# A change to a kernel

A Trainium2 kernel in raw Bass. Each change is traced through the code before it is run; then its result is given, and at the end why.

## The inputs

From the reference program:

~~~python
kernel_name = 'mk_gnn_preln_d2_gnn_r8_deb6c0'
~~~

The reference program's inputs, by name, type and shape:

~~~text
x: float32 [6250, 256]
src: int32 [200000]
dst: int32 [200000]
edge_weight: float32 [200000]
L0_gnn_theta_w: float32 [256, 256]
L0_gnn_theta_b: float32 [256]
L0_gnn_phi_w: float32 [256, 256]
L0_gnn_phi_b: float32 [256]
L1_gnn_W1: float32 [256, 256]
L1_gnn_b1: float32 [256]
L1_gnn_W2: float32 [256, 256]
L1_gnn_b2: float32 [256]
L1_gnn_eps: float32 [1]
L1_gnn_offset: float32 [256]
L1_gnn_scale: float32 [256]
~~~

## The kernel

This version passes the check below. Parts that the changes do not touch are left out, as marked.

~~~python
import concourse.bass as bass
from concourse import mybir
from contextlib import ExitStack
F32 = mybir.dt.float32
I32 = mybir.dt.int32
BF16 = mybir.dt.bfloat16
ALU = mybir.AluOpType
ACT = mybir.ActivationFunctionType
AX = mybir.AxisListType
P = 128
HALF = 16
BATCH = 4
SLOTS = 4
ITER_STEPS = 2 * HALF
ITER_BATCHES = ITER_STEPS // BATCH
PEEL = 2
GROUP = 7
TABLES = BATCH
# ... lines 19 to 21 left out
def two_gnn_layers(nc, x, src, dst, edge_weight, theta_w, theta_b, phi_w, phi_b,
                   w1, b1, w2, b2, eps, offset, scale, out):
    N, D = x.shape
    E = src.shape[0]
    KH = D // P
    NB = -(-N // P)
    NFULL, NREST = N // P, N % P
    CP = -(-E // (P * ITER_STEPS)) * ITER_STEPS
    ITERS = CP // ITER_STEPS
    NHALF = CP // HALF
    GROUPS = NB // GROUP
# ... lines 33 to 37 left out
    table_hw = nc.dram_tensor("table_hw", [NB * P, D], F32).ap()
    states = nc.dram_tensor("states", [P * CP + NB * P, D], F32).ap()
    edge_rows = states[0:P * CP, :].rearrange("(p k) d -> p k d", p=P)
    ROWS = NB * P + P
    sums = nc.dram_tensor("sums", [TABLES * ROWS, D], F32).ap()
    ctx = ExitStack()
    with ctx:
        def sb(name, shape, dt=F32):
            return ctx.enter_context(nc.sbuf_tensor(name, shape, dt))
        def sem(name):
            return ctx.enter_context(nc.semaphore(name))
        x_sb = sb("x_sb", [P, NB, D])
        a_sb = sb("a_sb", [P, NB, D])
# ... lines 51 to 53 left out
        sring = sb("sring", [P, SLOTS * BATCH, D])
        rows_n = sb("rows_n", [P, GROUP, D])
# ... lines 56 to 65 left out
        pairs = pair_rows[:, :].rearrange("p (a s q) -> p a s q", a=2, s=BATCH)
# ... lines 67 to 69 left out
        ident = sb("ident", [P, P])
# ... lines 71 to 77 left out
        wb_t = sb("wb_t", [P, KH, D])
        wa_t = sb("wa_t", [P, KH, D])
        w1_sb = sb("w1_sb", [P, KH, D])
# ... lines 81 to 85 left out
        scale_rows = sb("scale_rows", [P, D])
        eps1 = sb("eps1", [P, 1])
        ln = sb("ln", [P, NB, 2])
# ... lines 89 to 103 left out
        has = sb("has", [P, NB])
        rows_in = gring[:, 0:GROUP, :]
        rows_t = gring[:, 7:7 + GROUP, :]
        rows_u = sring[:, 0:GROUP, :]
        rows_h = sring[:, 7:7 + GROUP, :]
        bank = [ctx.enter_context(nc.psum_tensor(f"bank{n}", [P, 512], F32)) for n in range(8)]
        hist_ps = bank[0][:, 0:NB]
# ... lines 111 to 116 stand in the diff
        table_row = sb("table_row", [P, HALF])
        spare_f = sb("spare_f", [P, 1])
        before_me = sb("before_me", [P, P])
        twins = sb("twins", [P, 2, BATCH])
        shift = sb("shift", [P, BATCH])
        pair_waste = sb("pair_waste", [P, 2, BATCH, P], BF16)
        target = sb("target", [P, SLOTS, BATCH], I32)
        window = sb("window", [P, P])
        window_t = sb("window_t", [P, P])
        first_chunk = sb("first_chunk", [P, GROUP], I32)
# ... lines 127 to 136 stand in the diff
        edges_loaded, rows_loaded, mats_loaded = sem("edges_loaded"), sem("rows_loaded"), sem("mats_loaded")
# ... lines 138 to 143 left out
        p_turned, p_copied, p_product, p_evac = (sem(f"p_{n}") for n in ("turned", "copied", "product", "evac"))
        rows_stored = [sem(f"rows_stored{b}") for b in range(GROUP)]
        STORED = 16 * GROUPS
# ... lines 147 to 155 left out
        zeroed, zero_stored = sem("zeroed"), sem("zero_stored")
        start_gathered, start_ready, pairs_ready = sem("start_gathered"), sem("start_ready"), sem("pairs_ready")
# ... lines 158 to 164 stand in the diff
        own_made = sem("own_made")
        own_stored = [sem(f"own_stored{b}") for b in range(GROUP)]
        sums_loaded = [sem(f"sums_loaded{b}") for b in range(GROUP)]
        halved = sem("halved")
# ... lines 169 to 177 left out
        n_index = sem("n_index")
        n_gathered = [sem(f"n_gathered{b}") for b in range(GROUP)]
        n_comb, n_relu, n_x, n_stat, n_root, n_inverse, n_ln, n_norm, n_turned, n_copied, n_product, n_evac = (
# ... lines 181 to 186 stand in the diff
                step(t, t % GROUP, t // GROUP)
            with eng.Fori(PEEL, GROUPS) as g:
                for b in range(GROUP):
                    step(g * GROUP + b, b, g)
            for t in range(NB, NB + lag):
                step(t, t % GROUP, t // GROUP)
        def uses(g, b, back):
            return g - 1 if b < back else g
        def live(t, back):
            return not isinstance(t, int) or 0 <= t - back < NB
        def later(t, n):
            return not isinstance(t, int) or t >= n
        def at(t, back):
            return t - back
        def blk(tile, t):
            if isinstance(t, int):
                return tile[:, t, :]
            return tile[:, bass.ds(t, 1), :].rearrange("p a d -> p (a d)")
        def col(tile, t, n=None):
            if n is None:
                return tile[:, t:t + 1] if isinstance(t, int) else tile[:, bass.ds(t, 1)]
            if isinstance(t, int):
                return tile[:, t, n:n + 1]
            return tile[:, bass.ds(t, 1), n:n + 1].rearrange("p a d -> p (a d)")
        @block.sync
        def _(sp):
# ... lines 213 to 217 left out
            for g in range(1, GROUPS):
                hi = min(g * GROUP + GROUP, NFULL)
                sp.dma_start(x_sb[:, g * GROUP:hi, :], x_blocks[:, g * GROUP:hi, :]).then_inc(x_loaded, 16)
            sp.dma_start(x_sb[0:NREST, NFULL, :], x[NFULL * P:N, :]).then_inc(x_loaded, 16)
            def store_b(t, b, g):
# ... lines 223 to 228 stand in the diff
                    k = (i * ITER_BATCHES + b) * BATCH
# ... lines 230 to 244 stand in the diff
                for b in range(ITER_BATCHES):
                    r = b % SLOTS
                    n = i * ITER_BATCHES + b
                    if not first or b >= SLOTS:
                        sp.wait_ge(start_ready, n - SLOTS + 1)
                    sp.dma_start(gring[:, r * BATCH:(r + 1) * BATCH, :],
                                 edge_rows[:, bass.ds(n * BATCH, BATCH), :]).then_inc(streamed[r], 16)
            stream(0, True)
            with sp.Fori(1, ITERS) as i:
# ... lines 254 to 277 stand in the diff
        def _(pool):
# ... lines 279 to 299 left out
            pool.affine_select(out=before_me[:, :], in_=before_me[:, :], compare_op=ALU.is_gt, fill=0.0,
                               base=0, pattern=[[-1, P]], channel_multiplier=1).then_inc(const_made, 1)
# ... lines 302 to 314 stand in the diff
                    if not first or b >= SLOTS:
                        pool.wait_ge(folded[0], (i * ITER_BATCHES + b - SLOTS + 1) * BATCH)
# ... lines 317 to 332 left out
            pool.indirect_dma_start(rows_h[:, 0, :], None, states,
                                    bass.IndirectOffsetOnAxis(ap=fix_i[:, 0:1], axis=0)).then_inc(fix_gathered, 16)
            pool.wait_ge(fix_made, 1)
# ... lines 336 to 364 stand in the diff
                                    bass.IndirectOffsetOnAxis(ap=start_dst[:, :], axis=0)).then_inc(start_gathered, 16)
            for b in range(GROUP):
                pool.wait_ge(own_stored[b], 16 * GROUPS)
# ... lines 368 to 374 stand in the diff
                            pool.wait_ge(scattered[s], 16 * n)
                        pool.sem_inc(table_free, 1)
                        pool.indirect_dma_start(
                            sums, bass.IndirectOffsetOnAxis(ap=target[:, b % SLOTS, s:s + 1], axis=0),
                            message[:, b % SLOTS * BATCH + s, :], None, compute_op=ALU.add).then_inc(scattered[s], 16)
# ... lines 380 to 390 stand in the diff
            for tile, array in ((dst_i, dst), (src_sb, src), (w_f, edge_weight)):
                act.dma_start(tile[0:PFULL, 0:CP], array[0:PFULL * CP].rearrange("(p k) -> p k", k=CP))\
# ... lines 393 to 402 left out
            act.dma_start(w1_sb[:, :, :], w1.rearrange("(k p) d -> p k d", p=P)).then_inc(mats_loaded, 16)
            act.dma_start(w2_sb[:, :, :], w2.rearrange("(k p) d -> p k d", p=P)).then_inc(mats_loaded, 16)
            def root(stat, done, t, b, layer):
# ... lines 406 to 411 stand in the diff
                    if later(u, GROUP):
                        act.wait_ge(p_turned, u - GROUP + 1)
                    act.activation(rows_u[:, c, :], blk(x_sb, u), ACT.Relu, bias=col(ln, u, 1), scale=col(ln, u, 0))\
# ... lines 415 to 430 stand in the diff
                    if not (first and h == 0):
                        act.wait_ge(folded[0], u * HALF)
# ... lines 433 to 453 left out
            act.activation(idx_chunk[:, 0, :], src_sb[:, 0:HALF], ACT.Copy).then_inc(idx_ready, 1)
            iteration0(0, True)
# ... lines 456 to 493 stand in the diff
                    flags[:, bass.ds(u, 1), 3, :].rearrange("p a s -> p (a s)")
                now = src_sb[:, bass.ds(u * HALF, HALF)]
                act.activation(flag_chunk1[:, h, 0:2], f, ACT.Copy)
                act.activation(flag_chunk1[:, h, START], k, ACT.Copy, bias=1.0, scale=-1.0)
                act.activation(flag_chunk1[:, h, SRC], now, ACT.Copy)
# ... lines 499 to 512 stand in the diff
                act.wait_ge(window_turned, i + 1)
                act.activation(window_t[:, :], turned_ps, ACT.Copy).then_inc(window_copied, 1)
            def iteration1(i, first):
                for b in range(ITER_BATCHES):
# ... lines 517 to 523 left out
                    for s in range(BATCH):
                        k = (b * BATCH + s) % HALF
# ... lines 526 to 566 stand in the diff
            for m in range(2):
# ... lines 568 to 574 left out
            def turn(bank_ap, rows, done):
                for k in range(KH):
                    last = pe.transpose(bank_ap[:, k * P:(k + 1) * P], rows[:, k * P:(k + 1) * P], ident[:, :])
                last.then_inc(done, 1)
            def product(bank_ap, rows_turned, weights, done, bias=()):
                for k in range(KH):
                    last = pe.matmul(bank_ap, rows_turned[:, k * P:(k + 1) * P], weights[:, k, :],
                                     start=(k == 0), stop=(k == KH - 1 and not bias))
                for n, row in enumerate(bias):
                    last = pe.matmul(bank_ap, ones[0:1, :], row, start=False, stop=(n == len(bias) - 1))
# ... lines 585 to 603 stand in the diff
                    pe.wait_ge(s_copied, i)
                else:
                    pe.wait_ge(p_copied, NB)
# ... lines 607 to 635 left out
            for k in range(KH):
                last = pe.transpose(mm[0][:, k * P:(k + 1) * P], carry_t[:, k, 0:P], ident[:, :])
# ... lines 638 to 657 stand in the diff
                pe.wait_ge(window_copied, i + 1)
# ... lines 659 to 702 stand in the diff
            def chain(instruction):
# ... lines 704 to 748 left out
            def statistics(rows, stat, t, b):
                dve.sem_inc(dve_waited, 1)
                dve.bn_stats(bn[:, b, :], rows).then_inc(stat, 1)
                dve.wait_ge(stat, 2 * t + 1)
                dve.sem_inc(dve_waited, 1)
                dve.bn_aggr(mv[:, b, :], bn[:, b, :]).then_inc(stat, 1)
            def factors(root, inverse, done, t, b):
                dve.wait_ge(root, t + 1)
                dve.reciprocal(col(ln, t, 0), std[:, b:b + 1]).then_inc(inverse, 1)
                dve.wait_ge(inverse, t + 1)
# ... lines 759 to 764 stand in the diff
                    if isinstance(t, int):
# ... lines 766 to 777 stand in the diff
                    r, h = b % SLOTS, b * BATCH // HALF
                    n = i * ITER_BATCHES + b
# ... lines 780 to 786 left out
                    for s in range(BATCH):
# ... lines 788 to 795 left out
                        last = dve.tensor_scalar(onehot[:, b % 2, s, P:P + NB], iota_f[:, 0:NB],
                                                 flag_chunk[:, h, 1, k:k + 1], None, ALU.is_equal)
# ... lines 798 to 803 stand in the diff
# ... lines 804 to 825 left out
            for k in range(KH):
                last = dve.tensor_tensor_scan(carry_t[:, k, 1:P + 1], gate_rows[:, :],
# ... lines 828 to 831 left out
# ... lines 832 to 859 stand in the diff
                    n = i * ITER_BATCHES + b
                    if b * BATCH % HALF == 0:
# ... lines 862 to 870 stand in the diff
                            dve.wait_ge(folded[1], n * BATCH + s)
# ... lines 872 to 922 stand in the diff
# ... lines 923 to 936 left out
~~~

## The check

Each version is built for the chip and then run in the instruction-level simulator with its race detector on. The run must end, and the outputs must be finite and agree with the reference within bounds. A version can fail by a data race, a semaphore race, a deadlock, NaN or inf, wrong values, a read of memory that it has not written, or a refusal by the build. The simulator fills memory that was never written with NaN and refuses most reads of bytes that still belong to an earlier tile. The race detector takes semaphore waits and drains, with what follows from them, as order. Queue order serves between TensorE's matmuls and transposes, except in the row-tile case below; on another engine it does not order a compute instruction's write after an earlier compute instruction's read, whatever the distance. It also counts as data races, when nothing orders them, two engines on one PSUM bank and 32-partition quadrant, reads included; two matmuls from different row tiles of one tiling mode into one bank and quadrant; and two Pool instructions in which different Q7 cores both read or both write the same 16 partitions, the cores being counted from each operand's start partition. A wait on an engine's compute instruction covers its earlier compute instructions. Most reads of SBUF or PSUM bytes last written under another tensor's name are refused, padding included.

## Change 1, to the kernel above

~~~diff
--- before.py
+++ after.py
@@ -111,6 +111,7 @@
         tp = [bank[1][:, 0:D], bank[2][:, 0:D]]
         mm = [bank[3][:, 0:D], bank[4][:, 0:D]]
         message = a_sb[:, 0:SLOTS * BATCH, :]
+        sources = a_sb[:, SLOTS * BATCH:SLOTS * BATCH + 4, :].rearrange("p (a s) (t q) -> p a (s t) q", a=2, q=P)
         block_sums = a_sb[:, 0:GROUP * TABLES, :].rearrange("p (b r) d -> p b r d", r=TABLES)
         flag_chunk1 = sb("flag_chunk1", [P, 2, 6, HALF])
         KEEP, WEIGHT, START, SRC, SPARE, TARGET = range(6)
@@ -127,10 +128,9 @@
         first_edge = sb("first_edge", [P, NB], I32)
         spare_edge = sb("spare_edge", [P, NB])
         node_i = sb("node_i", [P, NB], I32)
-        src_rows = [bank[0], bank[3]]
+        spread_ps = [bank[0], bank[3]]
         turned_ps = bank[0][:, 0:P]
-        def combined(s):
-            return bank[1 + s % 2][:, 0:D]
+        combined = [bank[1], bank[2]]
         def started(r, s):
             return bank[4 + 2 * r + s // 2][:, (s % 2) * D:(s % 2 + 1) * D]
         x0_loaded, x_loaded, theta_loaded = sem("x0_loaded"), sem("x_loaded"), sem("theta_loaded")
@@ -158,7 +158,7 @@
         window_ready, window_turned, window_copied = sem("window_ready"), sem("window_turned"), sem("window_copied")
         src_spread, combined_ready, message_ready = sem("src_spread"), sem("combined_ready"), sem("message_ready")
         target_ready, table_free = sem("target_ready"), sem("table_free")
-        message_read, shift_made = sem("message_read"), sem("shift_made")
+        sources_copied, shift_made = sem("sources_copied"), sem("shift_made")
         streamed = [sem(f"streamed{r}") for r in range(SLOTS)]
         scattered = [sem(f"scattered{r}") for r in range(TABLES)]
         hw_scattered = [sem(f"hw_scattered{b}") for b in range(GROUP)]
@@ -181,6 +181,7 @@
             [sem(f"n{l}_{n}") for l in range(2)] for n in
             ("comb", "relu", "x", "stat", "root", "inverse", "ln", "norm", "turned", "copied", "product", "evac"))
         n_scaled, n_out = sem("n1_scaled"), sem("n1_out")
+        zero_rows = rows_n[:, 0:TABLES, :]
         block = ctx.enter_context(nc.Block())
         def over_blocks(eng, step, lag):
             for t in range(PEEL * GROUP):
@@ -223,6 +224,9 @@
                 sp.wait_ge(p_evac, t + 1)
                 sp.dma_start(table_b[bass.ds(t * P, P), :], rows_n[:, b, :]).then_inc(rows_stored[b], 16)
             over_blocks(sp, store_b, 0)
+            tables = sums.rearrange("(r t p) d -> p r t d", r=TABLES, p=P)
+            sp.wait_ge(zeroed, 1)
+            sp.dma_start(tables[:, :, NB, :], zero_rows).then_inc(zero_stored, 16)
             with sp.Fori(0, ITERS) as i:
                 for b in range(ITER_BATCHES):
                     r = b % SLOTS
@@ -230,15 +234,19 @@
                     sp.wait_ge(folded[0], k + BATCH)
                     sp.dma_start(edge_rows[:, bass.ds(k, BATCH), :],
                                  sring[:, r * BATCH:(r + 1) * BATCH, :]).then_inc(stored[r], 16)
+                    if b == 2:
+                        sp.dma_start(tables[:, 1:TABLES, bass.ds(i, 1), :].rearrange("p r a d -> p (r a) d"),
+                                     zero_rows[:, 1:TABLES]).then_inc(zero_stored, 16)
+                    if b == 6:
+                        sp.dma_start(states[bass.ds(i * P + P * CP, P), :], zero_rows[:, 0]).then_inc(zero_stored, 16)
             def store_hw(t, b, g):
-                if live(t, 0):
-                    sp.wait_ge(n_evac[0], t + 1)
-                    sp.dma_start(table_hw[bass.ds(t * P, P), :], rows_n[:, b, :]).then_inc(rows_stored[b], 16)
-                if live(t, 1):
-                    u, c = at(t, 1), (b - 1) % GROUP
+                if live(t, 7):
+                    u, c = at(t, 7), (b - 7) % GROUP
+                    sp.wait_ge(n_evac[0], u + 1)
+                    sp.dma_start(table_hw[bass.ds(u * P, P), :], rows_n[:, c, :]).then_inc(rows_stored[c], 16)
                     sp.wait_ge(own_made, u + 1)
                     sp.dma_start(sums[bass.ds(u * P, P), :], blk(a_sb, u)).then_inc(own_stored[c], 16)
-            over_blocks(sp, store_hw, 1)
+            over_blocks(sp, store_hw, 7)
             for b in range(GROUP):
                 sp.wait_ge(hw_scattered[b], 16 * GROUPS)
             def stream(i, first):
@@ -254,24 +262,19 @@
                 stream(i, False)
             for r in range(TABLES):
                 sp.wait_ge(scattered[r], 16 * CP // TABLES)
-            tables = sums.rearrange("(r t p) d -> p r t d", r=TABLES, p=P)
-            def load_sums(t, b, later_ones):
-                if later_ones:
-                    sp.wait_ge(n_comb[1], t - GROUP + 1)
-                at_t = tables[:, :, t, :] if isinstance(t, int) else \
-                    tables[:, :, bass.ds(t, 1), :].rearrange("p r a d -> p (r a) d")
-                sp.dma_start(block_sums[:, b], at_t).then_inc(sums_loaded[b], 16)
-            for b in range(GROUP):
-                load_sums(b, b, False)
-            def store_out(t, b, rows=P):
-                sp.wait_ge(n_out, t + 1)
-                sp.dma_start(out[bass.ds(t * P, rows), :], rows_h[0:rows, b, :]).then_inc(rows_stored[b], 16)
-            with sp.Fori(0, GROUPS - 1) as g:
-                for b in range(GROUP):
-                    load_sums((g + 1) * GROUP + b, b, True)
-                    store_out(g * GROUP + b, b)
-            for t in range(NB - GROUP, NB):
-                store_out(t, t % GROUP, P if t < NFULL else NREST)
+            def nodes1(t, b, g):
+                if live(t, 0):
+                    if later(t, GROUP):
+                        sp.wait_ge(n_turned[1], t - GROUP + 1)
+                    at_t = tables[:, :, t, :] if isinstance(t, int) else \
+                        tables[:, :, bass.ds(t, 1), :].rearrange("p r a d -> p (r a) d")
+                    sp.dma_start(block_sums[:, b], at_t).then_inc(sums_loaded[b], 16)
+                if live(t, 8):
+                    u, c = at(t, 8), (b - 8) % GROUP
+                    rows = NREST if isinstance(u, int) and u == NFULL else P
+                    sp.wait_ge(n_out, u + 1)
+                    sp.dma_start(out[bass.ds(u * P, rows), :], rows_h[0:rows, c, :]).then_inc(rows_stored[c], 16)
+            over_blocks(sp, nodes1, 8)
             for b in range(GROUP):
                 sp.wait_ge(rows_stored[b], 3 * STORED)
         @block.gpsimd
@@ -302,13 +305,6 @@
             for s in range(HALF):
                 last = pool.memset(table_row[:, s:s + 1], float(s % TABLES * ROWS))
             last.then_inc(const_made, 1)
-            pool.memset(a_sb[:, :, :], 0.0).then_inc(zeroed, 1)
-            pool.wait_ge(zeroed, 1)
-            for first_row, k in [(r * ROWS, NB) for r in range(1, TABLES)] + [(r * ROWS + NB * P, 1) for r in range(TABLES)]:
-                pool.dma_start(sums[first_row:first_row + P * k, :].rearrange("(p k) d -> p (k d)", k=k),
-                               a_sb[:, 0:k, :].rearrange("p k d -> p (k d)")).then_inc(zero_stored, 16)
-            pool.dma_start(states[P * CP:P * CP + P * NB, :].rearrange("(p k) d -> p (k d)", k=NB),
-                           a_sb[:, :, :].rearrange("p k d -> p (k d)")).then_inc(zero_stored, 16)
             def gather_edges(i, first):
                 for b in range(ITER_BATCHES):
                     r, h = b % SLOTS, b * BATCH // HALF
@@ -336,29 +332,29 @@
             pool.indirect_dma_start(states, bass.IndirectOffsetOnAxis(ap=fix_i[:, 0:1], axis=0),
                                     rows_h[:, 1, :], None).then_inc(fix_stored, 16)
             pool.wait_ge(fix_stored, 16)
-            pool.wait_ge(zero_stored, 16 * 2 * TABLES)
+            pool.wait_ge(zero_stored, 16 * (2 * ITERS + 1))
             pool.wait_ge(last_ready, 1)
             def nodes0(t, b, g):
                 if live(t, 0):
                     if later(t, GROUP):
                         pool.wait_ge(n_comb[0], t - GROUP + 1)
                     pool.tensor_copy(last_chunk[:, b:b + 1], col(last_i, t)).then_inc(n_index, 1)
-                if live(t, 5):
-                    u, c = at(t, 5), (b - 5) % GROUP
-                    if later(u, GROUP):
-                        pool.wait_ge(hw_scattered[c], 16 * uses(g, b, 5))
+                if live(t, 7):
+                    u, c = at(t, 7), (b - 7) % GROUP
+                    if later(u, GROUP):
+                        pool.wait_ge(hw_scattered[c], 16 * uses(g, b, 7))
                     pool.tensor_copy(first_chunk[:, c:c + 1], col(first_edge, u)).then_inc(n_index, 1)
                     pool.wait_ge(n_evac[0], u + 1)
-                pool.wait_ge(n_index, (t + 1 if live(t, 0) else NB) + (t - 4 if live(t, 5) else 0))
+                pool.wait_ge(n_index, (t + 1 if live(t, 0) else NB) + (t - 6 if live(t, 7) else 0))
                 pool.sem_inc(waited, 1)
                 if live(t, 0):
                     pool.indirect_dma_start(rows_in[:, b, :], None, states,
                                             bass.IndirectOffsetOnAxis(ap=last_chunk[:, b:b + 1], axis=0))\
                         .then_inc(n_gathered[b], 16)
-                if live(t, 5):
+                if live(t, 7):
                     pool.indirect_dma_start(states, bass.IndirectOffsetOnAxis(ap=first_chunk[:, c:c + 1], axis=0),
                                             rows_n[:, c, :], None).then_inc(hw_scattered[c], 16)
-            over_blocks(pool, nodes0, 5)
+            over_blocks(pool, nodes0, 7)
             for b in range(GROUP):
                 pool.wait_ge(rows_stored[b], 2 * STORED)
             pool.indirect_dma_start(sring[:, SLOTS * BATCH - 1, :], None, table_hw,
@@ -368,7 +364,7 @@
             def scatter_edges(i, first):
                 for b in range(ITER_BATCHES):
                     n = i * ITER_BATCHES + b
-                    pool.wait_ge(message_ready, n + 1)
+                    pool.wait_ge(message_ready, 2 * n + 2)
                     pool.wait_ge(target_ready, n + 1)
                     for s in range(BATCH):
                         if not first or b > 0:
@@ -380,11 +376,6 @@
             scatter_edges(0, True)
             with pool.Fori(1, ITERS) as i:
                 scatter_edges(i, False)
-            def nodes1(t, b, g):
-                pool.wait_ge(sums_loaded[b], 16 * (g + 1))
-                pool.tensor_tensor(block_sums[:, b, 0:2], block_sums[:, b, 0:2], block_sums[:, b, 2:4], ALU.add)\
-                    .then_inc(halved, 1)
-            over_blocks(pool, nodes1, 0)
         @block.scalar
         def _(act):
             act.wait_ge(filled, 5)
@@ -406,6 +397,12 @@
                 act.wait_ge(stat, 2 * t + 2)
                 act.activation(std[:, b:b + 1], mv[:, b, 1:2], ACT.Sqrt, bias=ln_eps[:, layer:layer + 1]).then_inc(done, 1)
             def prelude(t, b, g):
+                if live(t, 3):
+                    u, c = at(t, 3), (b - 3) % GROUP
+                    act.wait_ge(p_product, u + 1)
+                    if later(u, GROUP):
+                        act.wait_ge(rows_stored[c], 16 * uses(g, b, 3))
+                    act.activation(rows_n[:, c, :], mm[c % 2], ACT.Copy).then_inc(p_evac, 1)
                 if live(t, 1):
                     u, c = at(t, 1), (b - 1) % GROUP
                     act.wait_ge(p_ln, u + 1)
@@ -415,16 +412,9 @@
                         .then_inc(p_norm, 1)
                 if live(t, 0):
                     root(p_stat, p_root, t, b, 0)
-                if live(t, 3):
-                    u, c = at(t, 3), (b - 3) % GROUP
-                    act.wait_ge(p_product, u + 1)
-                    if later(u, GROUP):
-                        act.wait_ge(rows_stored[c], 16 * uses(g, b, 3))
-                    act.activation(rows_n[:, c, :], mm[c % 2], ACT.Copy).then_inc(p_evac, 1)
             act.wait_ge(zeros_made, 3)
             act.wait_ge(wt_ready, 2)
             over_blocks(act, prelude, 3)
-            act.wait_ge(zero_stored, 16 * 2 * TABLES)
             def iteration0(i, first):
                 for h in range(2):
                     u = 2 * i + h
@@ -456,38 +446,39 @@
             with act.Fori(1, ITERS) as i:
                 iteration0(i, False)
             def nodes0(t, b, g):
-                if live(t, 0):
-                    act.wait_ge(n_comb[0], t + 1)
-                    act.activation(rows_u[:, b, :], rows_u[:, b, :], ACT.Relu, scale=col(has, t)).then_inc(n_relu[0], 1)
-                if live(t, 2):
-                    u, c = at(t, 2), (b - 2) % GROUP
-                    act.wait_ge(n_ln[0], u + 1)
-                    if later(u, GROUP):
-                        act.wait_ge(n_turned[0], u - GROUP + 1)
-                    act.activation(rows_h[:, c, :], blk(x_sb, u), ACT.Relu, bias=col(ln, u, 1), scale=col(ln, u, 0))\
-                        .then_inc(n_norm[0], 1)
-                if live(t, 1):
-                    root(n_stat[0], n_root[0], at(t, 1), (b - 1) % GROUP, 0)
-                if live(t, 3):
-                    u, c = at(t, 3), (b - 3) % GROUP
+                if live(t, 6):
+                    u, c = at(t, 6), (b - 6) % GROUP
+                    act.wait_ge(n_product[0], u + 1)
+                    if later(u, GROUP):
+                        act.wait_ge(rows_stored[c], STORED + 16 * uses(g, b, 6))
+                        act.wait_ge(hw_scattered[c], 16 * uses(g, b, 6))
+                        act.wait_ge(own_made, u - GROUP + 1)
+                    act.activation(rows_n[:, c, :], mm[c % 2], ACT.Copy).then_inc(n_evac[0], 1)
+                if live(t, 5):
+                    u, c = at(t, 5), (b - 5) % GROUP
                     act.wait_ge(n_turned[0], u + 1)
                     if later(u, GROUP):
                         act.wait_ge(n_product[0], u - GROUP + 1)
                     act.activation(rows_t[:, c, :], tp[c % 2], ACT.Copy).then_inc(n_copied[0], 1)
                 if live(t, 4):
                     u, c = at(t, 4), (b - 4) % GROUP
-                    act.wait_ge(n_product[0], u + 1)
-                    if later(u, GROUP):
-                        act.wait_ge(rows_stored[c], STORED + 16 * uses(g, b, 4))
-                        act.wait_ge(hw_scattered[c], 16 * uses(g, b, 4))
-                        act.wait_ge(own_made, u - GROUP + 1)
-                    act.activation(rows_n[:, c, :], mm[c % 2], ACT.Copy).then_inc(n_evac[0], 1)
+                    act.wait_ge(n_ln[0], u + 1)
+                    if later(u, GROUP):
+                        act.wait_ge(n_turned[0], u - GROUP + 1)
+                    act.activation(rows_h[:, c, :], blk(x_sb, u), ACT.Relu, bias=col(ln, u, 1), scale=col(ln, u, 0))\
+                        .then_inc(n_norm[0], 1)
+                if live(t, 3):
+                    root(n_stat[0], n_root[0], at(t, 3), (b - 3) % GROUP, 0)
+                if live(t, 2):
+                    u, c = at(t, 2), (b - 2) % GROUP
+                    act.wait_ge(n_comb[0], u + 1)
+                    act.activation(rows_u[:, c, :], rows_u[:, c, :], ACT.Relu, scale=col(has, u)).then_inc(n_relu[0], 1)
             act.wait_ge(fix_stored, 16)
-            over_blocks(act, nodes0, 4)
+            act.wait_ge(zero_stored, 16 * (2 * ITERS + 1))
+            over_blocks(act, nodes0, 6)
             def stage1(u, h, first):
                 if not first:
                     act.wait_ge(target_ready, (u - 1) * (HALF // BATCH))
-                    act.wait_ge(pairs_ready, (u - 1) * (HALF // BATCH))
                 f = flags[:, u, 3:5, :] if isinstance(u, int) else \
                     flags[:, bass.ds(u, 1), 3:5, :].rearrange("p a k s -> p (a k) s")
                 k = flags[:, u, 3, :] if isinstance(u, int) else \
@@ -499,14 +490,13 @@
                 act.activation(flag_chunk1[:, h, SPARE], now, ACT.Identity, bias=spare_f[:, 0:1], scale=-1.0)\
                     .then_inc(flag_ready[1], 1)
             def messages(n, b, first):
-                for s in range(BATCH):
-                    act.wait_ge(combined_ready, n * BATCH + s + 1)
-                    if s == 0 and not first:
+                for j in range(2):
+                    act.wait_ge(combined_ready, 2 * n + j + 1)
+                    if j == 0 and not first:
                         act.wait_ge(table_free, (n - 2) * BATCH)
-                    last = act.activation(message[:, b % SLOTS * BATCH + s, :], combined(s), ACT.Copy)
-                    last.then_inc(message_read, 1)
-                act.wait_ge(message_read, (n + 1) * BATCH)
-                act.sem_inc(message_ready, 1)
+                    k = b % SLOTS * BATCH + 2 * j
+                    act.activation(message[:, k:k + 2, :].rearrange("p s d -> p (s d)"), combined[j][:, :], ACT.Copy)\
+                        .then_inc(message_ready, 1)
             def window_in(i):
                 act.activation(window[:, :], src_sb[:, bass.ds(i * ITER_STEPS, P)], ACT.Copy).then_inc(window_ready, 1)
             def window_out(i):
@@ -526,41 +516,48 @@
                         last = act.activation(started(b % 2, s), gring[:, b % SLOTS * BATCH + s, :], ACT.Copy,
                                               scale=flag_chunk1[:, h, START, k:k + 1])
                     last.then_inc(start_ready, 1)
-                    if not first or b > 0:
-                        messages(n - 1, (b - 1) % SLOTS, first and b <= SLOTS)
+                    if b == 0:
+                        window_out(i)
+                    if not first or b >= 2:
+                        messages(n - 2, (b - 2) % SLOTS, first and b < 2 + SLOTS)
+                    act.wait_ge(src_spread, n + 1)
+                    if not first or b >= 2:
+                        act.wait_ge(pairs_ready, n - 1)
+                    act.activation(sources[:, b % 2].rearrange("p s q -> p (s q)"), spread_ps[b % 2][:, :], ACT.Copy)\
+                        .then_inc(sources_copied, 1)
                     if b == SLOTS:
                         window_in(i + 1)
-                window_out(i + 1)
             act.wait_ge(own_made, NB)
             for b in range(GROUP):
                 act.wait_ge(own_stored[b], 16 * GROUPS)
             window_in(0)
-            window_out(0)
             iteration1(0, True)
             with act.Fori(1, ITERS) as i:
                 iteration1(i, False)
+            window_out(ITERS)
+            messages(CP // BATCH - 2, SLOTS - 2, False)
             messages(CP // BATCH - 1, SLOTS - 1, False)
             def nodes1(t, b, g):
-                if live(t, 0):
-                    act.wait_ge(n_turned[1], t + 1)
-                    if later(t, GROUP):
-                        act.wait_ge(n_product[1], t - GROUP + 1)
-                    act.activation(rows_t[:, b, :], tp[b % 2], ACT.Relu).then_inc(n_copied[1], 1)
-                if live(t, 1):
-                    u, c = at(t, 1), (b - 1) % GROUP
+                if live(t, 6):
+                    u, c = at(t, 6), (b - 6) % GROUP
+                    act.wait_ge(n_ln[1], u + 1)
+                    act.activation(rows_n[:, c, :], rows_n[:, c, :], ACT.Identity, bias=col(ln, u, 1),
+                                   scale=col(ln, u, 0)).then_inc(n_norm[1], 1)
+                if live(t, 5):
+                    root(n_stat[1], n_root[1], at(t, 5), (b - 5) % GROUP, 1)
+                if live(t, 4):
+                    u, c = at(t, 4), (b - 4) % GROUP
                     act.wait_ge(n_product[1], u + 1)
                     if later(u, GROUP):
                         act.wait_ge(n_scaled, u - GROUP + 1)
                     act.activation(rows_n[:, c, :], mm[c % 2], ACT.Relu).then_inc(n_evac[1], 1)
-                if live(t, 2):
-                    u, c = at(t, 2), (b - 2) % GROUP
-                    act.wait_ge(n_ln[1], u + 1)
-                    act.wait_ge(n_evac[1], u + 1)
-                    act.activation(rows_n[:, c, :], rows_n[:, c, :], ACT.Identity, bias=col(ln, u, 1),
-                                   scale=col(ln, u, 0)).then_inc(n_norm[1], 1)
-                if live(t, 1):
-                    root(n_stat[1], n_root[1], at(t, 1), (b - 1) % GROUP, 1)
-            over_blocks(act, nodes1, 2)
+                if live(t, 3):
+                    u, c = at(t, 3), (b - 3) % GROUP
+                    act.wait_ge(n_turned[1], u + 1)
+                    if later(u, GROUP):
+                        act.wait_ge(n_product[1], u - GROUP + 1)
+                    act.activation(rows_t[:, c, :], tp[c % 2], ACT.Relu).then_inc(n_copied[1], 1)
+            over_blocks(act, nodes1, 6)
         @block.tensor
         def _(pe):
             pe.wait_ge(const_made, 5)
@@ -585,19 +582,19 @@
                 last.then_inc(done, 1)
             pe.wait_ge(wt_ready, 2)
             def prelude(t, b, g):
-                if live(t, 1):
-                    u, c = at(t, 1), (b - 1) % GROUP
+                if live(t, 3):
+                    u, c = at(t, 3), (b - 3) % GROUP
+                    pe.wait_ge(p_copied, u + 1)
+                    if later(u, 1 if c == 0 else 2):
+                        pe.wait_ge(p_evac, u if c == 0 else u - 1)
+                    product(mm[c % 2], rows_t[:, c, :], wb_t, p_product)
+                if live(t, 2):
+                    u, c = at(t, 2), (b - 2) % GROUP
                     pe.wait_ge(p_norm, u + 1)
                     if later(u, 1 if c == 0 else 2):
                         pe.wait_ge(p_copied, u if c == 0 else u - 1)
                     turn(tp[c % 2], rows_u[:, c, :], p_turned)
-                if live(t, 2):
-                    u, c = at(t, 2), (b - 2) % GROUP
-                    pe.wait_ge(p_copied, u + 1)
-                    if later(u, 1 if c == 0 else 2):
-                        pe.wait_ge(p_evac, u if c == 0 else u - 1)
-                    product(mm[c % 2], rows_t[:, c, :], wb_t, p_product)
-            over_blocks(pe, prelude, 2)
+            over_blocks(pe, prelude, 3)
             def iteration0(i, first):
                 pe.wait_ge(s_norm, i + 1)
                 if not first:
@@ -638,20 +635,20 @@
             last.then_inc(carry_turned, 1)
             pe.wait_ge(fix_made, 1)
             def nodes0(t, b, g):
-                if live(t, 2):
-                    u, c = at(t, 2), (b - 2) % GROUP
+                if live(t, 6):
+                    u, c = at(t, 6), (b - 6) % GROUP
+                    pe.wait_ge(n_copied[0], u + 1)
+                    if later(u, 1 if c == 0 else 2):
+                        pe.wait_ge(n_evac[0], u if c == 0 else u - 1)
+                    product(mm[c % 2], rows_t[:, c, :], w1_sb, n_product[0])
+                if live(t, 5):
+                    u, c = at(t, 5), (b - 5) % GROUP
                     pe.wait_ge(n_norm[0], u + 1)
                     if later(u, 1 if c == 0 else 2):
                         pe.wait_ge(n_copied[0], u if c == 0 else u - 1)
                     turn(tp[c % 2], rows_h[:, c, :], n_turned[0])
-                if live(t, 3):
-                    u, c = at(t, 3), (b - 3) % GROUP
-                    pe.wait_ge(n_copied[0], u + 1)
-                    if later(u, 1 if c == 0 else 2):
-                        pe.wait_ge(n_evac[0], u if c == 0 else u - 1)
-                    product(mm[c % 2], rows_t[:, c, :], w1_sb, n_product[0])
             pe.wait_ge(mats_loaded, 32)
-            over_blocks(pe, nodes0, 3)
+            over_blocks(pe, nodes0, 6)
             def turn_window(i):
                 pe.wait_ge(window_ready, i + 1)
                 pe.transpose(turned_ps, window[:, :], ident[:, :]).then_inc(window_turned, 1)
@@ -659,44 +656,51 @@
             def spread(n, b):
                 for s in range(BATCH):
                     k = b * BATCH + s
-                    last = pe.matmul(src_rows[b % 2][:, s * P:(s + 1) * P], ident[:, k:k + 1].to_broadcast([P, P]),
+                    last = pe.matmul(spread_ps[b % 2][:, s * P:(s + 1) * P], ident[:, k:k + 1].to_broadcast([P, P]),
                                      window_t[:, :], start=True, stop=True)
                 last.then_inc(src_spread, 1)
             def iteration1(i, first):
                 for b in range(ITER_BATCHES):
                     n = i * ITER_BATCHES + b
                     if not (first and b == 0):
-                        pe.wait_ge(pairs_ready, n)
+                        pe.wait_ge(sources_copied, n)
                     if b == ITER_BATCHES - 1:
                         turn_window(i + 1)
                     spread(n + 1, (b + 1) % ITER_BATCHES)
                     pe.wait_ge(pairs_ready, n + 1)
                     pe.wait_ge(folded[1], (n + 1) * BATCH)
-                    for s in range(BATCH):
-                        if not (first and b == 0 and s < 2):
-                            pe.wait_ge(message_read, n * BATCH + s - 1)
-                        pe.matmul(combined(s), pairs[:, b % 2, s, :], sring[:, b % SLOTS * BATCH + s, :],
-                                  start=True, stop=True).then_inc(combined_ready, 1)
+                    for j in range(2):
+                        if not (first and b == 0):
+                            pe.wait_ge(message_ready, 2 * n + j - 1)
+                        for s in (2 * j, 2 * j + 1):
+                            last = pe.matmul(combined[j][:, s % 2 * D:(s % 2 + 1) * D], pairs[:, b % 2, s, :],
+                                             sring[:, b % SLOTS * BATCH + s, :], start=True, stop=True)
+                        last.then_inc(combined_ready, 1)
             pe.wait_ge(n_evac[0], NB)
             turn_window(0)
             spread(0, 0)
             iteration1(0, True)
             with pe.Fori(1, ITERS) as i:
                 iteration1(i, False)
-            pe.wait_ge(message_read, CP)
+            pe.wait_ge(message_ready, 2 * CP // BATCH)
             def nodes1(t, b, g):
-                if live(t, 0):
-                    pe.wait_ge(n_comb[1], t + 1)
-                    if later(t, 1 if b == 0 else 2):
-                        pe.wait_ge(n_copied[1], t if b == 0 else t - 1)
-                    turn(tp[b % 2], rows_u[:, b, :], n_turned[1])
-                if live(t, 1):
-                    u, c = at(t, 1), (b - 1) % GROUP
+                if live(t, 4):
+                    u, c = at(t, 4), (b - 4) % GROUP
                     pe.wait_ge(n_copied[1], u + 1)
                     if later(u, 1 if c == 0 else 2):
                         pe.wait_ge(n_evac[1], u if c == 0 else u - 1)
                     product(mm[c % 2], rows_t[:, c, :], w2_sb, n_product[1], (b2_row[:, :],))
-            over_blocks(pe, nodes1, 1)
+                if live(t, 3):
+                    u, c = at(t, 3), (b - 3) % GROUP
+                    pe.wait_ge(sums_loaded[c], 16 * (uses(g, b, 3) + 1))
+                    if later(u, 1 if c == 0 else 2):
+                        pe.wait_ge(n_copied[1], u if c == 0 else u - 1)
+                    for k in range(KH):
+                        for r in range(TABLES):
+                            last = pe.matmul(tp[c % 2][:, k * P:(k + 1) * P], block_sums[:, c, r, k * P:(k + 1) * P],
+                                             ident[:, :], start=(r == 0), stop=(r == TABLES - 1))
+                    last.then_inc(n_turned[1], 1)
+            over_blocks(pe, nodes1, 4)
         @block.vector
         def _(dve):
             chained = [0]
@@ -759,6 +763,12 @@
                 dve.scalar_tensor_tensor(col(ln, t, 1), mv[:, b, 0:1], -1.0, col(ln, t, 0), ALU.mult, ALU.mult)\
                     .then_inc(done, 1)
             def prelude(t, b, g):
+                if live(t, 2):
+                    u, c = at(t, 2), (b - 2) % GROUP
+                    dve.wait_ge(p_turned, u + 1)
+                    if later(u, GROUP):
+                        dve.wait_ge(p_product, u - GROUP + 1)
+                    dve.tensor_copy(rows_t[:, c, :], tp[c % 2]).then_inc(p_copied, 1)
                 if live(t, 1):
                     factors(p_root, p_inverse, p_ln, at(t, 1), (b - 1) % GROUP)
                 if live(t, 0):
@@ -766,12 +776,6 @@
                         if t in (0, GROUP):
                             dve.wait_ge(x_loaded if t else x0_loaded, 16 * GROUPS if t else 16)
                     statistics(blk(x_sb, t), p_stat, t, b)
-                if live(t, 2):
-                    u, c = at(t, 2), (b - 2) % GROUP
-                    dve.wait_ge(p_turned, u + 1)
-                    if later(u, GROUP):
-                        dve.wait_ge(p_product, u - GROUP + 1)
-                    dve.tensor_copy(rows_t[:, c, :], tp[c % 2]).then_inc(p_copied, 1)
             over_blocks(dve, prelude, 2)
             def iteration0(i, first):
                 for b in range(ITER_BATCHES):
@@ -798,6 +802,7 @@
                     last.then_inc(onehot_ready, 1)
             for b in range(GROUP):
                 dve.wait_ge(rows_stored[b], STORED)
+            dve.memset(zero_rows, 0.0).then_inc(zeroed, 1)
             chain(dve.memset(sring[:, SLOTS * BATCH - 1, :], 0.0))
             iteration0(0, True)
             with dve.Fori(1, ITERS) as i:
@@ -832,28 +837,44 @@
             dve.scalar_tensor_tensor(rows_h[:, 1, :], mm[0], cont_neg, rows_h[:, 0, :], ALU.add, ALU.max)\
                 .then_inc(fix_made, 1)
             def nodes0(t, b, g):
-                if live(t, 0):
-                    dve.wait_ge(n_gathered[b], 16 * (g + 1))
-                    if later(t, GROUP):
-                        dve.wait_ge(n_x[0], t - GROUP + 1)
-                    dve.tensor_tensor(rows_u[:, b, :], rows_in[:, b, :], blk(a_sb, t), ALU.add).then_inc(n_comb[0], 1)
-                if live(t, 2):
-                    factors(n_root[0], n_inverse[0], n_ln[0], at(t, 2), (b - 2) % GROUP)
-                if live(t, 1):
-                    u, c = at(t, 1), (b - 1) % GROUP
-                    dve.wait_ge(n_relu[0], u + 1)
-                    dve.tensor_tensor(blk(x_sb, u), blk(x_sb, u), rows_u[:, c, :], ALU.add).then_inc(n_x[0], 1)
-                    dve.wait_ge(n_x[0], u + 1)
-                    statistics(blk(x_sb, u), n_stat[0], u, c)
-                if live(t, 5):
-                    u, c = at(t, 5), (b - 5) % GROUP
+                if live(t, 7):
+                    u, c = at(t, 7), (b - 7) % GROUP
                     dve.wait_ge(n_evac[0], u + 1)
                     dve.scalar_tensor_tensor(blk(a_sb, u), rows_n[:, c, :], eps1[:, 0:1], b1_rows[:, :],
                                              ALU.mult, ALU.add).then_inc(own_made, 1)
+                if live(t, 4):
+                    factors(n_root[0], n_inverse[0], n_ln[0], at(t, 4), (b - 4) % GROUP)
+                if live(t, 3):
+                    u, c = at(t, 3), (b - 3) % GROUP
+                    dve.wait_ge(n_relu[0], u + 1)
+                    dve.tensor_tensor(blk(x_sb, u), blk(x_sb, u), rows_u[:, c, :], ALU.add).then_inc(n_x[0], 1)
+                if live(t, 2):
+                    u, c = at(t, 2), (b - 2) % GROUP
+                    dve.wait_ge(n_gathered[c], 16 * (uses(g, b, 2) + 1))
+                    if later(u, GROUP):
+                        dve.wait_ge(n_x[0], u - GROUP + 1)
+                    dve.tensor_tensor(rows_u[:, c, :], rows_in[:, c, :], blk(a_sb, u), ALU.add).then_inc(n_comb[0], 1)
+                if live(t, 3):
+                    u, c = at(t, 3), (b - 3) % GROUP
+                    dve.wait_ge(n_x[0], u + 1)
+                    statistics(blk(x_sb, u), n_stat[0], u, c)
             dve.wait_ge(s_evac, ITERS)
             dve.wait_ge(rows_loaded, 16 * 7)
             chain(dve.tensor_scalar(eps1[:, :], eps1[:, :], 1.0, None, ALU.add))
-            over_blocks(dve, nodes0, 5)
+            over_blocks(dve, nodes0, 7)
+            def shift_of(n, b):
+                k = b * BATCH % HALF
+                dve.wait_ge(pairs_ready, n + 1)
+                dve.scalar_tensor_tensor(shift[:, :], twins[:, b % 2, :], 0.0,
+                                         flag_chunk1[:, b * BATCH // HALF, SPARE, k:k + BATCH],
+                                         ALU.is_gt, ALU.mult).then_inc(shift_made, 1)
+            def target_of(n, b, first):
+                k = b * BATCH % HALF
+                dve.wait_ge(shift_made, n + 1)
+                if not first:
+                    dve.wait_ge(table_free, (n - 2) * BATCH)
+                dve.tensor_tensor(target[:, b % SLOTS, :], shift[:, :],
+                                  flag_chunk1[:, b * BATCH // HALF, TARGET, k:k + BATCH], ALU.add).then_inc(target_ready, 1)
             def iteration1(i, first):
                 for b in range(ITER_BATCHES):
                     r, h = b % SLOTS, b * BATCH // HALF
@@ -862,9 +883,9 @@
                         dve.wait_ge(flag_ready[1], 2 * i + h + 1)
                         dve.tensor_tensor(flag_chunk1[:, h, TARGET], flag_chunk1[:, h, SRC], table_row[:, :], ALU.add)
                     if not first or b >= 2:
-                        dve.wait_ge(combined_ready, (n - 1) * BATCH)
+                        dve.wait_ge(combined_ready, 2 * (n - 1))
                     dve.wait_ge(start_ready, n + 1)
-                    dve.wait_ge(src_spread, n + 1)
+                    dve.wait_ge(sources_copied, n + 1)
                     for s in range(BATCH):
                         k = (b * BATCH + s) % HALF
                         if not (first and b == 0 and s == 0):
@@ -872,51 +893,44 @@
                         dve.scalar_tensor_tensor(sring[:, r * BATCH + s, :], sring[:, (r * BATCH + s - 1) % (SLOTS * BATCH), :],
                                                  flag_chunk1[:, h, KEEP, k:k + 1], started(b % 2, s),
                                                  ALU.mult, ALU.add).then_inc(folded[1], 1)
-                        sources = src_rows[b % 2][:, s * P:(s + 1) * P]
-                        dve.tensor_scalar(pairs[:, b % 2, s, :], sources, flag_chunk1[:, h, SRC, k:k + 1],
+                        dve.tensor_scalar(pairs[:, b % 2, s, :], sources[:, b % 2, s], flag_chunk1[:, h, SRC, k:k + 1],
                                           flag_chunk1[:, h, WEIGHT, k:k + 1], ALU.is_equal, ALU.mult)
-                        last = dve.scalar_tensor_tensor(pair_waste[:, b % 2, s], sources, flag_chunk1[:, h, SRC, k:k + 1],
+                        last = dve.scalar_tensor_tensor(pair_waste[:, b % 2, s], sources[:, b % 2, s],
+                                                        flag_chunk1[:, h, SRC, k:k + 1],
                                                         before_me[:, :], ALU.is_equal, ALU.mult,
                                                         accum_out=twins[:, b % 2, s:s + 1])
+                        if s == 0 and not (first and b == 0):
+                            shift_of(n - 1, (b - 1) % ITER_BATCHES)
+                        if s == 1 and not (first and b == 0):
+                            target_of(n - 1, (b - 1) % ITER_BATCHES, first and b <= SLOTS)
                     last.then_inc(pairs_ready, 1)
-                    dve.wait_ge(pairs_ready, n + 1)
-                    k = b * BATCH % HALF
-                    dve.scalar_tensor_tensor(shift[:, :], twins[:, b % 2, :], 0.0, flag_chunk1[:, h, SPARE, k:k + BATCH],
-                                             ALU.is_gt, ALU.mult).then_inc(shift_made, 1)
-                    dve.wait_ge(shift_made, n + 1)
-                    if not first or b >= SLOTS:
-                        dve.wait_ge(table_free, (n - 2) * BATCH)
-                    dve.tensor_tensor(target[:, r, :], shift[:, :], flag_chunk1[:, h, TARGET, k:k + BATCH], ALU.add)\
-                        .then_inc(target_ready, 1)
                     if b == 4:
                         dve.tensor_tensor(blk(x_sb, i), blk(x_sb, i), off_rows[:, :], ALU.add).then_inc(side_done, 1)
             dve.wait_ge(start_gathered, 16)
             iteration1(0, True)
             with dve.Fori(1, ITERS) as i:
                 iteration1(i, False)
+            shift_of(CP // BATCH - 1, ITER_BATCHES - 1)
+            target_of(CP // BATCH - 1, ITER_BATCHES - 1, False)
             dve.wait_ge(side_done, ITERS)
             def nodes1(t, b, g):
-                if live(t, 0):
-                    dve.wait_ge(halved, t + 1)
-                    if later(t, GROUP):
-                        dve.wait_ge(n_turned[1], t - GROUP + 1)
-                    dve.tensor_tensor(rows_u[:, b, :], block_sums[:, b, 0], block_sums[:, b, 1], ALU.add)\
-                        .then_inc(n_comb[1], 1)
-                if live(t, 2):
-                    factors(n_root[1], n_inverse[1], n_ln[1], at(t, 2), (b - 2) % GROUP)
-                if live(t, 1):
-                    u, c = at(t, 1), (b - 1) % GROUP
+                if live(t, 7):
+                    u, c = at(t, 7), (b - 7) % GROUP
+                    dve.wait_ge(n_norm[1], u + 1)
+                    if later(u, GROUP):
+                        dve.wait_ge(rows_stored[c], 2 * STORED + 16 * uses(g, b, 7))
+                    dve.tensor_tensor(rows_h[:, c, :], rows_n[:, c, :], scale_rows[:, :], ALU.mult).then_inc(n_scaled, 1)
+                if live(t, 6):
+                    factors(n_root[1], n_inverse[1], n_ln[1], at(t, 6), (b - 6) % GROUP)
+                if live(t, 5):
+                    u, c = at(t, 5), (b - 5) % GROUP
                     dve.wait_ge(n_evac[1], u + 1)
                     statistics(rows_n[:, c, :], n_stat[1], u, c)
-                if live(t, 3):
-                    u, c = at(t, 3), (b - 3) % GROUP
-                    dve.wait_ge(n_norm[1], u + 1)
-                    if later(u, GROUP):
-                        dve.wait_ge(rows_stored[c], 2 * STORED + 16 * uses(g, b, 3))
-                    dve.tensor_tensor(rows_h[:, c, :], rows_n[:, c, :], scale_rows[:, :], ALU.mult).then_inc(n_scaled, 1)
+                if live(t, 7):
+                    u, c = at(t, 7), (b - 7) % GROUP
                     dve.wait_ge(n_scaled, u + 1)
                     dve.tensor_tensor(rows_h[:, c, :], rows_h[:, c, :], blk(x_sb, u), ALU.add).then_inc(n_out, 1)
-            over_blocks(dve, nodes1, 3)
+            over_blocks(dve, nodes1, 7)
 _INS = ['x', 'src', 'dst', 'edge_weight', 'L0_gnn_theta_w', 'L0_gnn_theta_b', 'L0_gnn_phi_w', 'L0_gnn_phi_b',
         'L1_gnn_W1', 'L1_gnn_b1', 'L1_gnn_W2', 'L1_gnn_b2', 'L1_gnn_eps', 'L1_gnn_offset', 'L1_gnn_scale']
 def kernel(**inputs):
~~~

### Trace

1. Hunks in order.
- `sources` is a view of `a_sb[:, 16:20]`; `spread_ps` is banks 0 and 3; `combined` is whole banks 1 and 2; `message_read` becomes `sources_copied`.
- `zero_rows` is `rows_n[:, 0:4]`. The Pool memset of `a_sb` and its zero DMAs give way to a DVE memset and SP DMAs on `zero_stored`.
- SP `store_hw` lag becomes 7; SP `nodes1` gets lag 8.
- Pool: `nodes0` lag 7, `message_ready` counts two per batch, `nodes1` removed.
- ACT, PE and DVE: stages reordered in the prelude, `nodes0` and `nodes1`. In edge loop 1, messages run two batches late, sources are copied to SBUF, and targets come one batch late.
- PE `nodes1` sums four tables by matmul against `ident`.

2. Shapes. `combined[j][:, s % 2 * D:...]` fills a 512-column bank, so D = 256. `sources` splits four 256-wide rows as a=2, s=2, t=2, q=128. The (s t) strides are 256 and 128, so they merge, and `sources[:, b % 2]` is 512 contiguous values, the width of `spread_ps`. Legal for ACT.

3. Zeroing counts. One DMA comes before the loop and two per trip (b==2, b==6), giving 16*(2*ITERS+1), the value ACT and Pool wait for. Does ITERS trips cover NB blocks? The kept line `blk(x_sb, i) ... off_rows` adds the offset to one block per trip, and nothing else printed does, so ITERS = NB. Tables 1..3 get blocks 0..NB-1, all four get block NB, and table 0 gets its blocks from `own_stored`. Shapes are [128,4,256], [128,3,256] and [128,256].

4. Lifetime of `zero_rows`. DVE waits for `rows_stored[b] >= STORED` before the memset, and SP has issued those stores before `wait_ge(zeroed, 1)`, so there is no cycle. The next writer is `n_evac[0]`, and ACT waits for the full `zero_stored` before `nodes0`.

5. Can the fix gather and store on `states` meet an unfinished zero write? Pool waits for `zero_stored` only after `fix_stored`, and ACT's earlier wait is gone. The zero writes touch rows from P*CP up. The construction of `fix_i` is left out. It repairs a carried run's row inside a partition, which suggests rows below P*CP. The kept `nodes0` already has gathers and scatters of `states` in flight together unordered, so whole-tensor overlap is not the criterion. A residual risk, not a finding.

6. Does any reader depend on the removed `a_sb` memset? `message`, `sources` and `block_sums` are all written before use. `nodes0` reads `blk(a_sb, t)` after `s_evac >= ITERS`, which the first edge loop's evacuations raise. The evacuation's own lines are left out.

7. Prelude. At step t: PE product(t-3), turn(t-2); ACT evac(t-3), norm(t-1), root(t); DVE copy(t-2). For t=10: product 7 needs copy 7 (DVE step 9), which needs turn 7 (PE step 9), which needs norm 7 (ACT step 8). Acyclic.

8. `nodes0`, t=20. Pool gathers 20 after comb 13 and evac 13. Evac 13 is first in ACT step 19 and needs product 13 (PE step 19), copy 13 (ACT step 18), and scatter, store and own of block 6, done at steps 13. ACT step 18 ends with relu 16, which needs comb 16 and gather 16. No cycle. `n_index` at t=20 is 21+14, the copies made; in the tail it is NB + (t-6), ending at 2*NB. `uses(g, b, 7)` is always g-1, the group of t-7.

9. `nodes0` reuse: comb waits for `n_x` seven blocks back; relu is in place; DVE waits for `n_x >= u+1` before the statistics. mv and bn rewrites have that wait after the earlier reads. Closed.

10. Edge loop 1, start. PE: turn_window(0), wait window_copied 1. ACT: window_in(0), start(0), window_out(0) at b==0, then src_spread 1, copy 0. DVE waits for sources_copied 1 and makes pairs 0. PE spreads batch 1, then combines batch 0. ACT b=2 reads messages(0).

11. Window change, n=8i+7. PE waits for sources_copied >= n, so bank 0 from batch n-1 is copied. It turns into bank 0 and waits for window_copied i+2. ACT gives it in trip i+1 after start(8i+8) and before messages(8i+6), whose combine PE has already issued. The start's free bank depends on an earlier fold; those wait lines (517 to 523) are left out. DVE can finish batch 8i+7's folds and pairs without PE, since sources 8i+7 were copied and `combined_ready >= 2(n-1)` covers 8i+5. No cycle.

12. Bank reuse. spread(n+1) writes the bank of n-1, and sources_copied >= n. Combine j waits for message_ready >= 2n+j-1: j=0 means (n-1, 0) is read, j=1 means (n-1, 1) is read. Two `start=True` matmuls share a bank; the Trainium skill's PSUM page says a start clears bits over the bank, not data, and neither half accumulates later, so both halves stay.

13. `sources` reuse: ACT waits for pairs_ready >= n-1, so batch n-2's reads are over. First write: `own_made` and `own_stored` are waited for.

14. Delayed targets. `shift` is single: could shift_of(n-1) overwrite it under target_of(n-2)? `wait_ge(pairs_ready, n)` is on batch n-1's last instruction, issued after target_of(n-2) at s==1. `twins[b%2]` at batch n is rewritten after `folded[1] >= 4n`, raised after shift_of(n-2). TARGET is written before shift, and shift_made is waited for. Parity for n-1 at b=0 is 7%2=1, correct.

15. Slots. target_of(m) waits for table_free 4(m-2): Pool has reached batch m-3 and seen scatter m-4 end. The unwaited cases are m<=3 (b<=4). messages(m) skips for b<6, so m<=3. Both match four slots.

16. `stage1` drops its pairs_ready wait. target_ready is raised by a DVE instruction after that batch's pairs, so it covers them. For chunk 2i+1 it waits for 8i, delivered in DVE batch 8i. A call at b==4 is safe; a call before start(8i) would hang. The call is left out, but DVE's `flag_ready[1], 2*i+h+1` at each half matches a call per half.

17. `nodes1`. SP loads t after `n_turned[1] >= t-6`. turn(t-7) at PE step t-4 needs copy(t-8), ACT step t-5, and dve scaled(t-12), whose store t-19 was issued at SP step t-11. No cycle. Matmul with lhsT=block and rhs=ident gives the transposed sum over r; each k group finishes before the next starts. The norm's dropped `n_evac` wait is implied by n_ln. `uses(g, b, 7)` gives g-1 earlier stores. The last block stores NREST rows at the int step NB+7.

18. Ends: message_ready 2*CP//4 is two per batch over CP/4 batches. Scatter completion precedes the load over `sources`, since scatters need messages, which need the last pairs.

19. Weighing: no fault is found. The riskiest new access is the ACT copy into `sources[:, b % 2]`, closed by `act.wait_ge(pairs_ready, n - 1)` and DVE's `sources_copied, n + 1`. The unseen `fix_i` rows and the `stage1` call keep some doubt. The forecast is a pass.

Verdict before the run: it passes the check (chance of passing: 77 in 100).

### Result

The version passed the check.

## Why change 1 passed

A near version deadlocked:

~~~text
DeadlockException: Deadlock detected!
simulate(): machine quiescent with 21 timeline(s) still parked — deadlock:
  The program has branches, so an instruction said to be still to come may never run.
  Core 0: PE is stuck at I-4444 (Matmult, kernel.py:658): window_copied (Sem161) is 49 and must be >= 50. Everything found on this core that adds to it has run; ACT I-3058 (Activation, kernel.py:504) is the last in program order.
  Core 0: SP is stuck at I-596 (EventSemaphore, just before kernel.py:271): scattered0 (Sem173) is 6256 and must be >= 6272. PL I-1712 (DMACopy, kernel.py:373) adds 16 on each pass of its loop, and PL is stuck in that loop at I-1914; 7 more instructions would add to it.
[cut]
~~~

From that version to this one:

~~~diff
--- before.py
+++ after.py
@@ -535,4 +535,5 @@
             with act.Fori(1, ITERS) as i:
                 iteration1(i, False)
+            window_out(ITERS)
             messages(CP // BATCH - 2, SLOTS - 2, False)
             messages(CP // BATCH - 1, SLOTS - 1, False)
~~~

The passing version could most easily have broken at the last trip's window handshake. `turn_window(i + 1)` runs on PE at every `b == ITER_BATCHES - 1`, the last trip included, and waits for `window_copied` to reach i + 2. Change 1 moved ACT's matching call to the head of a trip, `if b == 0: window_out(i)`. ACT therefore makes `ITERS` copies inside its trips, one fewer than PE asks for.

The near version shows it: `window_copied` "is 49 and must be >= 50". Its only difference is the missing `window_out(ITERS)` after the loop. With ITERS = 49 there are 392 batches. PE stops before combining batch 391, so `combined_ready` stays at 782 (inferred from the code). ACT can finish `messages(CP // BATCH - 2, ...)`, but `messages(CP // BATCH - 1, ...)` needs 783. Table 0 ends at 391 scatters, 6256, where SP needs 6272, as the message says.

The rule comes from the code: 50 waits by PE need 50 increments by ACT. The added call supplies the fiftieth, from a turn that PE has already issued. The version before the change made the same count with `window_out(0)` ahead of the loop and `window_out(i + 1)` at each trip's end.

On a chip. No chip run of this version is shown, and a pass in the simulator leaves that open.

The trace in hindsight. The forecast was right. Step 11 came closest: it traced PE's turn at n=8i+7 and said ACT "gives it in trip i+1". For the last trip, i = 48, there is no trip i+1, and neither step 11 nor the "Ends" of step 18 names `window_out(ITERS)`, the line that closes it. The last trip's handshake was thus not checked.

Steps 5, 6, 11 and 16 rested partly on left-out lines: the rows in `fix_i`, the evacuations behind `s_evac`, the start bank's wait and the `stage1` call. The pass settles those doubts for the simulator. The risk named last, the copy into `sources`, is closed by `pairs_ready, n - 1`, but it is not what the near version broke.

To carry over. When a handshake call moves from a trip's end to the next trip's head, count the waits and increments over the whole loop, and look for the one call that must now follow the loop. A middle trip does not show it.
